# A change to a kernel

A Trainium2 kernel in raw Bass. Each change is traced through the code before it is run; then its result is given, and at the end why.

## The inputs

From the reference program:

~~~python
kernel_name = 'mk_flamingo_gated_d4_seqx_r8_d86fb1'
~~~

The reference program's inputs, by name, type and shape:

~~~text
x: float32 [1, 1024, 128]
ctx_1024: float32 [1, 6404, 128]
mask_Bx1x1xS2_if1: int32 [1, 1, 1, 6404]
mask_Bx1x1xS2_ik0: int32 [1, 1, 1, 6404]
mask_BxS2_bf0: bool [1, 6404]
g_xattn: float32 [4]
g_ffn: float32 [4]
L0_xattn_Wq: float32 [128, 128]
L0_xattn_bq: float32 [128]
L0_xattn_Wk: float32 [128, 128]
L0_xattn_bk: float32 [128]
L0_xattn_Wv: float32 [128, 128]
L0_xattn_bv: float32 [128]
L0_xattn_Wo: float32 [128, 128]
L0_xattn_bo: float32 [128]
L0_ffn_gate_w: float32 [16, 128]
L0_ffn_expert_bias: float32 [16]
L0_ffn_w_gate: float32 [16, 128, 128]
L0_ffn_w_up: float32 [16, 128, 128]
L0_ffn_w_down: float32 [16, 128, 128]
L0_ffn_shared_gate_w: float32 [128, 128]
L0_ffn_shared_up_w: float32 [128, 128]
L0_ffn_shared_down_w: float32 [128, 128]
L1_xattn_wq: float32 [128, 128]
L1_xattn_bq: float32 [128]
L1_xattn_wk: float32 [128, 128]
L1_xattn_bk: float32 [128]
L1_xattn_wv: float32 [128, 128]
L1_xattn_bv: float32 [128]
L1_xattn_wo: float32 [128, 128]
L1_xattn_bo: float32 [128]
L1_ffn_W_in: float32 [128, 512]
L1_ffn_b_in: float32 [512]
L1_ffn_W_out: float32 [512, 128]
L1_ffn_b_out: float32 [128]
L2_xattn_Wq: float32 [128, 128]
L2_xattn_bq: float32 [128]
L2_xattn_Wk: float32 [128, 128]
L2_xattn_bk: float32 [128]
L2_xattn_Wv: float32 [128, 128]
L2_xattn_bv: float32 [128]
L2_xattn_Wo: float32 [128, 128]
L2_xattn_bo: float32 [128]
L2_ffn_Wqkv: float32 [6, 128, 3072]
L2_ffn_q_scale: float32 [6, 64]
L2_ffn_k_scale: float32 [6, 64]
L2_ffn_Wo: float32 [6, 1024, 128]
L2_ffn_ln_g: float32 [6, 128]
L2_ffn_ln_b: float32 [6, 128]
L2_ffn_W1: float32 [6, 128, 682]
L2_ffn_b1: float32 [6, 682]
L2_ffn_W2: float32 [6, 341, 128]
L2_ffn_b2: float32 [6, 128]
L3_xattn_Wq: float32 [128, 128]
L3_xattn_bq: float32 [128]
L3_xattn_Wkv: float32 [128, 256]
L3_xattn_bkv: float32 [256]
L3_xattn_Wout: float32 [128, 128]
L3_xattn_bout: float32 [128]
L3_ffn_router_w: float32 [128, 8]
L3_ffn_w1: float32 [8, 128, 352]
L3_ffn_w3: float32 [8, 128, 352]
L3_ffn_w2: float32 [8, 352, 128]
~~~

## The kernel

This version passes the check below. Parts that the changes do not touch are left out, as marked.

~~~python
from contextlib import ExitStack
import numpy as np
import concourse.bass as bass
from concourse import mybir
ALU = mybir.AluOpType
ACT = mybir.ActivationFunctionType
AX = mybir.AxisListType.X
F32 = mybir.dt.float32
BF16 = mybir.dt.bfloat16
I32 = mybir.dt.int32
ds = bass.ds
P = 128
D = 128
N = 1024
NT = N // P
H = 16
HD = D // H
# ... lines 18 to 32 stand in the diff
NEG1 = -1e30
LOWEST = -3e38
EPS = 1e-5
QC = 512
NQC = N // QC
G = 4
# ... lines 39 to 43 left out
VW = HD + 1
class Memory:
    def __init__(self, nc, ctx, tag):
        self.nc, self.ctx, self.tag, self.sems = nc, ctx, tag, []
        ctx.callback(self.clear)
    def sb(self, name, shape, dt=F32):
        return self.ctx.enter_context(self.nc.sbuf_tensor(f"{self.tag}_{name}", shape, dt))
    def ps(self, name, shape, dt=F32):
        return self.ctx.enter_context(self.nc.psum_tensor(f"{self.tag}_{name}", shape, dt))
    def sem(self, name):
        self.sems.append(self.nc.alloc_semaphore(f"{self.tag}_{name}"))
        return self.sems[-1]
# ... lines 56 to 59 left out
def chain(eng, sem):
    count = [0]
    def link(ins):
        count[0] += 1
        ins.then_inc(sem, 1)
        eng.wait_ge(sem, count[0])
    return link
def settle(eng, sem):
    eng.sem_inc(sem, 1)
# ... lines 69 to 72 left out
        block = ctx.enter_context(nc.Block())
        @block.gpsimd
        def _(pool):
            pool.memset(ident[:, :], 0.0).then_inc(zeroed, 1)
            pool.wait_ge(zeroed, 1)
            pool.affine_select(out=ident[:, :], in_=ident[:, :], compare_op=ALU.not_equal, fill=1.0,
                               base=0, pattern=[[-1, P]], channel_multiplier=1)
# ... lines 80 to 82 left out
        loaded = m.sem("loaded")
        block = ctx.enter_context(nc.Block())
        @block.sync
        def _(sp):
            sp.dma_start(xs[:, :, :], x[0].rearrange("(t p) d -> p t d", p=P)).then_inc(loaded, 16)
            sp.wait_ge(loaded, 16)
def store_rows(nc, xs, out):
    with ExitStack() as ctx:
        m = Memory(nc, ctx, "storex")
        stored = m.sem("stored")
        block = ctx.enter_context(nc.Block())
        @block.sync
# ... lines 95 to 274 stand in the diff
        stats, aggr = m.sb("stats", [P, NT, 6]), m.sb("aggr", [P, NT, 2])
        eps, std, rstd = m.sb("eps", [P, 1]), m.sb("std", [P, NT, 1]), m.sb("rstd", [P, NT, 1])
        xn = m.sb("xn", [P, NT, D])
        tp = m.ps("tp", [P, NT, P])
        step, var_ready, std_ready = m.sem("step"), m.sem("var_ready"), m.sem("std_ready")
        normed, turned = m.sem("normed"), m.sem("turned")
        block = ctx.enter_context(nc.Block())
# ... lines 282 to 297 left out
        def _(act):
            act.wait_ge(var_ready, 1)
            act.activation(std[:, :, :], aggr[:, :, 1:2], ACT.Sqrt, bias=eps[:, 0:1]).then_inc(std_ready, 1)
            for half in range(2):
                act.wait_ge(turned, half + 1)
                act.copy(xT[:, half * 512:(half + 1) * 512],
                         tp[:, half * 4:half * 4 + 4, :].rearrange("p t c -> p (t c)"))
        @block.tensor
        def _(pe):
            for t in range(NT):
                pe.wait_ge(normed, t + 1)
                last = pe.transpose(tp[:, t, :], xn[:, t, :], ident[:, :])
                if t % 4 == 3:
                    last.then_inc(turned, 1)
def queries(nc, xT, wq, bq, scale, qst, tag):
    with ExitStack() as ctx:
# ... lines 314 to 320 stand in the diff
                                             m.sem("ready"), m.sem("stored"))
        aux_ready = m.sem("aux_ready")
        block = ctx.enter_context(nc.Block())
        @block.sync
        def _(sp):
            sp.dma_start(w[:, :], wq).then_inc(loaded, 16)
# ... lines 327 to 336 stand in the diff
            pool.memset(aux[:, :, 1, :], 0.0).then_inc(aux_ready, 1)
        @block.tensor
        def _(pe):
            pe.wait_ge(loaded, 32)
            for half in range(2):
                last = pe.matmul(ps[:, half * 512:(half + 1) * 512], w[:, :], xT[:, half * 512:(half + 1) * 512],
                                 start=True, stop=True)
            last.then_inc(done, 1)
        @block.vector
        def _(dve):
            link = chain(dve, step)
# ... lines 348 to 363 stand in the diff
    W = 192
    NW = KPAD // W
    CT = CH // W
    UNITS = H * NT
    LINKS = 2 * ROUNDS - 1
    SLACK = 5e-7
    FLOOR = 100.0
# ... lines 371 to 377 stand in the diff
        work = m.sb("work", [P, NW, 8])
        best = m.sb("best", [P, 4, TOPK])
        edge = m.sb("edge", [P, 2, UNITS])
        ones, eighth, flag = m.sb("ones", [P, 1]), m.sb("eighth", [P, 1]), m.sb("flag", [P, 2])
# ... lines 382 to 385 left out
        k_loaded = [m.sem(f"k_loaded{i}") for i in range(2)]
        settled, dve_settled = m.sem("settled"), m.sem("dve_settled")
        scored, copied, rows_free = m.sem("scored"), m.sem("copied"), m.sem("rows_free")
        cand_ready, merged, flagged, counted = m.sem("cand_ready"), m.sem("merged"), m.sem("flagged"), m.sem("counted")
        decided, searched, step = m.sem("decided"), m.sem("searched"), m.sem("step")
        eighth_ready = m.sem("eighth_ready")
        block = ctx.enter_context(nc.Block())
# ... lines 393 to 400 stand in the diff
            load(1, 1)
            with sp.Fori(1, H // 2) as hp:
                for par in range(2):
                    sp.wait_ge(scored, hp * (2 * NT * NCH) + (par - 1) * NT * NCH)
                    load(hp * 2 + par, par)
        @block.tensor
        def _(pe):
            def count_flags():
                pe.matmul(flags[:, :], flag[:, 0:1], ones[:, :], start=True, stop=False)
# ... lines 410 to 417 stand in the diff
                            unit = hp * (2 * NT) + t2 * 2 + (par * NT + half)
                            for c in range(NCH):
                                pe.wait_ge(copied, unit * NCH + (c + 1))
                                settle(pe, settled)
# ... lines 422 to 427 left out
                        pe.wait_ge(flagged, hp * (2 * NT) + t2 * 2 + (par * NT + 2))
# ... lines 429 to 526 left out
def set_shift(nc, top, qst, ident, tag):
    with ExitStack() as ctx:
        m = Memory(nc, ctx, tag)
        neg, rest = m.sb("neg", [P, P]), m.sb("rest", [P, P])
        parts = m.sb("parts", [P, 3, P], BF16)
        tp = m.ps("tp", [P, P])
        turned, step, ready, stored = m.sem("turned"), m.sem("step"), m.sem("ready"), m.sem("stored")
        block = ctx.enter_context(nc.Block())
        @block.tensor
        def _(pe):
            pe.transpose(tp[:, :], top[:, :], ident[:, :]).then_inc(turned, 1)
        @block.vector
        def _(dve):
            link = chain(dve, step)
            dve.wait_ge(turned, 1)
            link(dve.tensor_scalar(neg[:, :], tp[:, :], -1.0, None, ALU.mult))
            link(dve.tensor_copy(parts[:, 0, :], neg[:, :]))
            link(dve.tensor_tensor(rest[:, :], neg[:, :], parts[:, 0, :], ALU.subtract))
            link(dve.tensor_copy(parts[:, 1, :], rest[:, :]))
            dve.tensor_tensor(parts[:, 2, :], rest[:, :], parts[:, 1, :], ALU.subtract).then_inc(ready, 1)
        @block.sync
        def _(sp):
            sp.wait_ge(ready, 1)
            for i in range(3):
# ... lines 551 to 557 stand in the diff
    SLOTS = 3
    PROBS = 3
    HEADS_AT = 3
    with ExitStack() as ctx:
        m = Memory(nc, ctx, tag)
        kg = [m.sb(f"kg{i}", [P, 2, KPAD], BF16) for i in range(2)]
# ... lines 564 to 572 left out
        kg_loaded, qb_loaded = ([m.sem(f"{n}_loaded{i}") for i in range(2)] for n in ("kg", "qb"))
# ... lines 574 to 577 left out
        block = ctx.enter_context(nc.Block())
        @block.sync
# ... lines 580 to 588 stand in the diff
                    sp.dma_start(qb[u % 2][64 * (j % 2):64 * (j % 2) + ROWS, j // 2, :],
                                 qst[g * G + j, 0:ROWS, qc * QC:(qc + 1) * QC]).then_inc(qb_loaded[u % 2], 16)
            load_queries(0)
            load_keys(0)
            sp.dma_start(v_all[:, :, :, :], vst_l).then_inc(v_loaded, 16)
# ... lines 594 to 601 left out
        def _(pe):
            def scores(n):
                tile, pair = n // 2, n % 2
# ... lines 605 to 611 stand in the diff
                    rows = slice(64 * half, 64 * half + ROWS)
                    last = pe.matmul(score[n % SLOTS][:, half, :], kg[u // NQC % 2][rows, pair, k * P:(k + 1) * P],
                                     qb[u % 2][rows, pair, :], start=True, stop=True)
# ... lines 615 to 670 left out
        def _(dve):
            def heads(u):
# ... lines 673 to 677 left out
                dve.tensor_tensor(
                    att[:, qc * QT:(qc + 1) * QT, g * (G * HD):(g + 1) * (G * HD)].rearrange("p i (j d) -> p i j d", d=HD),
                    out[:, :, :, 0:HD], rden[:, :, :, :].to_broadcast([P, QT, G, HD]), ALU.mult).then_inc(att_ready, 1)
            dve.memset(lower[:, :], -LOWER).then_inc(cleared, 1)
            dve.memset(zeros[:, :], 0.0).then_inc(cleared, 1)
            for tile in range(TILES):
# ... lines 684 to 688 left out
                                             op1=ALU.mult).then_inc(kept, 1)
# ... lines 690 to 696 stand in the diff
    CW = 494
    NC = -(-S2 // CW)
# ... lines 699 to 703 left out
    with ExitStack() as ctx:
        m = Memory(nc, ctx, tag)
        kg = [m.sb(f"kg{i}", [P, 2, KPAD], BF16) for i in range(2)]
# ... lines 707 to 711 left out
        partial, neg, rest = m.sb("partial", [P, 2, ITEMS, NC]), m.sb("neg", [P, ITEMS]), m.sb("rest", [P, ITEMS])
# ... lines 713 to 717 left out
        row = [m.ps(f"row{i}", [P, QC]) for i in range(3)]
        kg_loaded, qn_loaded = ([m.sem(f"{n}_loaded{i}") for i in range(2)] for n in ("kg", "qn"))
# ... lines 720 to 724 left out
        block = ctx.enter_context(nc.Block())
# ... lines 726 to 737 left out
        @block.sync
# ... lines 739 to 747 stand in the diff
                    sp.dma_start(qn[u % 2][64 * (j % 2):64 * (j % 2) + ROWS, j // 2, :],
                                 qst[g * G + j, 0:ROWS, qc * QC:(qc + 1) * QC]).then_inc(qn_loaded[u % 2], 16)
# ... lines 750 to 752 left out
            sp.dma_start(v_all[:, :, :, :], vst_l).then_inc(v_loaded, 16)
# ... lines 754 to 762 left out
        def _(pe):
            def row_fills(tile, pairs):
                for n in pairs:
# ... lines 766 to 772 stand in the diff
                    for half in range(2):
                        u, item, c = (n + half) // FILLS, (n + half) % FILLS // (2 * NC), (n + half) % (2 * NC) // 2
                        pair, i = item // QT, item % QT
                        rows = slice(64 * half, 64 * half + ROWS)
# ... lines 777 to 926 left out
        w, bias, gt = m.sb("w", [P, D]), m.sb("bias", [P, D]), m.sb("gt", [P, 1])
# ... lines 928 to 932 left out
        loaded, gate_ready, turned, aT_ready, done, step = (
            m.sem("loaded"), m.sem("gate_ready"), m.sem("turned"), m.sem("aT_ready"), m.sem("done"), m.sem("step"))
        block = ctx.enter_context(nc.Block())
        @block.sync
        def _(sp):
            sp.dma_start(w[:, :], wo).then_inc(loaded, 16)
            sp.dma_start(bias[:, :], bo.partition_broadcast(P)).then_inc(loaded, 16)
            sp.dma_start(gt[:, :], gate.partition_broadcast(P)).then_inc(loaded, 16)
# ... lines 941 to 954 left out
        def _(act):
            act.wait_ge(loaded, 48)
            act.activation(th[:, :], gt[:, :], ACT.Tanh).then_inc(gate_ready, 1)
            for half in range(2):
                act.wait_ge(turned, half + 1)
                act.copy(aT[:, half * 4:half * 4 + 4, :], tp[:, half * 4:half * 4 + 4, :]).then_inc(aT_ready, 1)
# ... lines 961 to 971 left out
def route_sigmoid(nc, xT, gate_w, bias, ident, comb, tag):
    E, ROUTE_SCALE = L0_E, 2.826
# ... lines 974 to 981 left out
        one = m.sb("one", [1, N])
        logit, tp = m.ps("logit", [P, NT, E]), m.ps("tp", [E, N])
        loaded, logits_done, scores_ready, step, ready, turned, out_ready, stored = (
            m.sem("loaded"), m.sem("logits_done"), m.sem("scores_ready"), m.sem("step"), m.sem("ready"),
            m.sem("turned"), m.sem("out_ready"), m.sem("stored"))
        block = ctx.enter_context(nc.Block())
        @block.sync
        def _(sp):
            sp.dma_start(w[:, :], gate_w).then_inc(loaded, 16)
            sp.dma_start(b[:, :], bias.partition_broadcast(P)).then_inc(loaded, 16)
            sp.wait_ge(out_ready, 2)
            sp.dma_start(comb[0:E, :], combT[:, :]).then_inc(stored, 16)
            sp.dma_start(comb[E:E + 1, :], one[:, :]).then_inc(stored, 16)
            sp.wait_ge(stored, 32)
# ... lines 996 to 1006 left out
        def _(act):
            act.wait_ge(logits_done, 1)
            act.activation(score[:, :, :], logit[:, :, :], ACT.Sigmoid).then_inc(scores_ready, 1)
            act.wait_ge(turned, 1)
            act.copy(combT[:, :], tp[:, :]).then_inc(out_ready, 1)
# ... lines 1012 to 1031 left out
def route_top2(nc, xT, router_w, ident, comb, tag):
    E, DUMMY = L3_E, -3e38
# ... lines 1034 to 1037 left out
        best, two = m.sb("best", [P, NT, 8]), m.sb("two", [P, NT, 8])
# ... lines 1039 to 1041 left out
        ps, tp = m.ps("ps", [P, NT, E]), m.ps("tp", [E, N])
        loaded, logits_done, step, diff_ready, ex_ready, ready, turned, out_ready, stored = (
            m.sem("loaded"), m.sem("logits_done"), m.sem("step"), m.sem("diff_ready"), m.sem("ex_ready"),
            m.sem("ready"), m.sem("turned"), m.sem("out_ready"), m.sem("stored"))
        block = ctx.enter_context(nc.Block())
        @block.sync
        def _(sp):
            sp.dma_start(w[:, :], router_w).then_inc(loaded, 16)
            sp.wait_ge(out_ready, 1)
            sp.dma_start(comb[0:E, :], combT[:, :]).then_inc(stored, 16)
            sp.wait_ge(stored, 16)
# ... lines 1053 to 1063 left out
        def _(act):
            act.wait_ge(diff_ready, 1)
            act.activation(ex[:, :, :], diff[:, :, :], ACT.Exp).then_inc(ex_ready, 1)
            act.wait_ge(turned, 1)
            act.copy(combT[:, :], tp[:, :]).then_inc(out_ready, 1)
# ... lines 1069 to 1091 left out
def experts(nc, xT, comb, w_gate, w_up, w_down, E, C, yT, tag):
    S = 2 * C
    HALF = N // 2
# ... lines 1095 to 1107 left out
        loaded = [m.sem(f"loaded{i}") for i in range(2)]
# ... lines 1109 to 1112 left out
        block = ctx.enter_context(nc.Block())
# ... lines 1114 to 1190 left out
        loaded, gate_ready, turned = m.sem("loaded"), m.sem("gate_ready"), m.sem("turned")
        block = ctx.enter_context(nc.Block())
        @block.sync
        def _(sp):
            sp.dma_start(gt[:, :], gate.partition_broadcast(P)).then_inc(loaded, 16)
        @block.scalar
        def _(act):
            act.wait_ge(loaded, 16)
            act.activation(th[:, :], gt[:, :], ACT.Tanh).then_inc(gate_ready, 1)
        @block.tensor
        def _(pe):
            for t in range(NT):
                last = pe.transpose(tp[:, t, :], yT[:, t * P:(t + 1) * P], ident[:, :])
                if t % 4 == 3:
                    last.then_inc(turned, 1)
        @block.vector
        def _(dve):
            dve.wait_ge(gate_ready, 1)
            for t in range(NT):
                if t % 4 == 0:
                    dve.wait_ge(turned, t // 4 + 1)
                dve.scalar_tensor_tensor(out=xs[:, t, :], in0=tp[:, t, :], scalar=th[:, 0:1], in1=xs[:, t, :],
                                         op0=ALU.mult, op1=ALU.add)
ROUND = 12582912.0
def quantized_ffn(nc, xT, w_inT, b_in, w_out, b_out, ident, yT, tag):
    F = 512
    C, HALF = F // P, N // 2
# ... lines 1218 to 1224 left out
        ones = m.sb("ones", [1, P])
        xmax, row, xstep, xmul, xall = (m.sb("xmax", [P, 1]), m.sb("row", [1, 1]), m.sb("xstep", [P, 2]),
                                        m.sb("xmul", [P, 2]), m.sb("xall", [P, 1]))
# ... lines 1228 to 1234 left out
        hp = m.ps("hp", [P, 2, HALF])
        yp = m.ps("yp", [P, 2, HALF])
        loaded, step, asked, given, hid_ready, hp_ready, y_ready, ready = (
            m.sem("loaded"), m.sem("step"), m.sem("asked"), m.sem("given"), m.sem("hid_ready"),
            m.sem("hp_ready"), m.sem("y_ready"), m.sem("ready"))
        block = ctx.enter_context(nc.Block())
        @block.sync
        def _(sp):
            sp.dma_start(wi[:, :, :], w_inT.rearrange("(c p) d -> p c d", p=P)).then_inc(loaded, 16)
            sp.dma_start(wo[:, :, :], w_out.rearrange("(c p) d -> p c d", p=P)).then_inc(loaded, 16)
            sp.dma_start(bi[:, :], b_in).then_inc(loaded, 16)
            sp.dma_start(bo[:, :], b_out.unsqueeze(1)).then_inc(loaded, 16)
# ... lines 1247 to 1326 left out
        def _(act):
            act.wait_ge(loaded, 64)
            for c in range(C):
                for half in range(2):
                    act.wait_ge(hp_ready, 2 * c + half + 1)
                    act.activation(hid[:, c, half * HALF:(half + 1) * HALF], hp[:, half, :], ACT.Gelu,
                                   bias=bi[:, c:c + 1], scale=fs[:, c:c + 1]).then_inc(hid_ready, 1)
DEPTH = 6
LH, LD = 16, 64
PAIRS = LH // 2
WIN = 32
TQ = P - WIN
# ... lines 1339 to 1342 left out
def local_transformer(nc, zT, a, ident):
    HALF = N // 2
# ... lines 1345 to 1347 left out
    with ExitStack() as ctx:
# ... lines 1349 to 1359 left out
        wv, wo = m.sb("wv", [P, LH * LD]), m.sb("wo", [P, PAIRS, D])
# ... lines 1361 to 1383 left out
        block = ctx.enter_context(nc.Block())
# ... lines 1385 to 1650 left out
        def _(dve):
# ... lines 1652 to 1707 left out
            for layer in range(DEPTH):
# ... lines 1709 to 1760 left out
                for half in range(2):
                    cols = slice(half * HALF, (half + 1) * HALF)
                    dve.scalar_tensor_tensor(out=zT[:, cols], in0=bank[6 + half], scalar=bias2[:, layer:layer + 1],
                                             in1=zT[:, cols], op0=ALU.add, op1=ALU.add).then_inc(S["z_ready"], 1)
def rotary_tables():
# ... lines 1766 to 1771 left out
    power = (t - f(N // 2)) / f(WIN // 2)
    scale = base[None, :] ** power[:, None]
    freqs, scale = (np.concatenate([v, v], -1).T.astype(f) for v in (freqs, scale))
    sign = np.where(np.arange(LD) < LD // 2, -1.0, 1.0).astype(f)[:, None]
# ... lines 1776 to 1782 stand in the diff
    comb = nc.dram_tensor("comb", (L0_E + 1, N), F32, kind="Internal").ap()
    score_scale = [1.0 / np.sqrt(D)] + 3 * [1.0 / np.sqrt(HD)]
    with ExitStack() as ctx:
        m = Memory(nc, ctx, "g")
        ident, xs, xT = m.sb("ident", [P, P]), m.sb("xs", [P, NT, D]), m.sb("xT", [P, N])
        def attention(l):
            with ExitStack() as stage:
                s = Memory(nc, stage, f"x{l}")
                top, att = s.sb("top", [P, H * NT]), s.sb("att", [P, NT, D])
# ... lines 1792 to 1802 stand in the diff
                s = Memory(nc, stage, f"y{l}")
                norm_transpose(nc, xs, ident, xT, f"nf{l}")
                y = xT if l == 2 else s.sb("yT", [P, N])
# ... lines 1806 to 1814 left out
                    experts(nc, xT, comb, a["f3_wg"], a["f3_wu"], a["f3_wd"], L3_E, L3_C, y, "e3")
# ... lines 1816 to 1825 stand in the diff
        store_rows(nc, xs, out)
def host_layout(i):
    pad = KPAD - S2
# ... lines 1829 to 1832 left out
    m3 = np.pad(np.asarray(i["mask_BxS2_bf0"]).reshape(-1), (0, pad), constant_values=True).astype(np.int32)
    a["mask3"] = m3
    a["mask3t"] = f(m3.reshape(KT, P).T)
    valid = (np.arange(KPAD) < S2).astype(np.float32)
# ... lines 1837 to 1889 left out
~~~

## The check

Each version is built for the chip and then run in the instruction-level simulator with its race detector on. The run must end, and the outputs must be finite and agree with the reference within bounds. A version can fail by a data race, a semaphore race, a deadlock, NaN or inf, wrong values, a read of memory that it has not written, or a refusal by the build. The simulator fills memory that was never written with NaN and refuses most reads of bytes that still belong to an earlier tile. The race detector takes semaphore waits and drains, with what follows from them, as order. Queue order serves between TensorE's matmuls and transposes, except in the row-tile case below; on another engine it does not order a compute instruction's write after an earlier compute instruction's read, whatever the distance. It also counts as data races, when nothing orders them, two engines on one PSUM bank and 32-partition quadrant, reads included; two matmuls from different row tiles of one tiling mode into one bank and quadrant; and two Pool instructions in which different Q7 cores both read or both write the same 16 partitions, the cores being counted from each operand's start partition. A wait on an engine's compute instruction covers its earlier compute instructions. Most reads of SBUF or PSUM bytes last written under another tensor's name are refused, padding included.

## Change 1, to the kernel above

~~~diff
--- before.py
+++ after.py
@@ -18,15 +18,11 @@
 S2 = 6404
 KT = -(-S2 // P)
 KPAD = KT * P
-TB = 3
-NB = KT // TB
-BK = TB * P
-assert NB * TB == KT
 LAYERS = 4
-K_PARTS = (0, 1, 2, 0, 1, 0)
-Q_PARTS = (0, 0, 0, 1, 1, 2)
-NPROD = len(K_PARTS)
-AUX = NPROD * HD
+PARTS = 3
+KROWS = PARTS * HD
+PRODUCTS = ((0, 3), (1, 2), (2, 1))
+AUX = sum(n for _, n in PRODUCTS) * HD
 ROWS = AUX + 6
 HROWS = 64
 NEG0 = -1e20
@@ -95,180 +91,172 @@
         def _(sp):
             sp.dma_start(out[0].rearrange("(t p) d -> p t d", p=P), xs[:, :, :]).then_inc(stored, 16)
             sp.wait_ge(stored, 16)
-def mask_rows(nc, mask0, mask1, mask3, padneg, kmask, kst):
+def load_key_rows(sp, dst, kst_h, kmask_l, sem):
+    row = 0
+    for _, n in PRODUCTS:
+        sp.dma_start(dst[row:row + n * HD, :].rearrange("(d s) c -> d s c", s=n),
+                     kst_h.rearrange("(d s) c -> d s c", s=PARTS)[:, 0:n, :]).then_inc(sem, 16)
+        row += n * HD
+    sp.dma_start(dst[AUX:ROWS, :], kmask_l).then_inc(sem, 16)
+KEY_LOADS = 16 * (len(PRODUCTS) + 1)
+def context_keys_values(nc, a, kmask, kst, vst):
+    CB = 4 * P
+    NCB = -(-KPAD // CB)
     with ExitStack() as ctx:
-        m = Memory(nc, ctx, "mask")
-        m0, m1 = m.sb("m0", [KT, P], I32), m.sb("m1", [KT, P], I32)
-        m3 = m.sb("m3", [KT, P], I32)
+        m = Memory(nc, ctx, "kv")
+        m0, m1, mk3 = (m.sb(n, [KT, P], I32) for n in ("m0", "m1", "mk3"))
         add = m.sb("add", [KT, LAYERS, P])
-        mid, low = m.sb("mid", [KT, LAYERS, P]), m.sb("low", [KT, LAYERS, P])
-        rows = m.sb("rows", [KT, LAYERS, 6, P], BF16)
-        loaded, step, rows_ready = m.sem("loaded"), m.sem("step"), m.sem("rows_ready")
-        rows_stored, copied = m.sem("rows_stored"), m.sem("copied")
+        amid, alow = m.sb("amid", [KT, LAYERS, P]), m.sb("alow", [KT, LAYERS, P])
+        arows = m.sb("arows", [KT, LAYERS, 6, P], BF16)
+        c_all = m.sb("c_all", [P, KPAD])
+        wk_sb, wv_sb = m.sb("wk", [P, LAYERS, D]), m.sb("wv", [P, LAYERS, D])
+        bk_sb, bv_sb = m.sb("bk", [P, LAYERS]), m.sb("bv", [P, LAYERS, D])
+        valid, valid3, m3, keep3 = (m.sb("valid", [P, KT]), m.sb("valid3", [P, KT]),
+                                    m.sb("m3", [P, KT], I32), m.sb("keep3", [P, KT]))
+        kf, rest = [m.sb(f"kf{i}", [P, LAYERS, CB]) for i in range(2)], m.sb("rest", [P, LAYERS, CB])
+        parts = [m.sb(f"parts{i}", [P, LAYERS, PARTS, CB], BF16) for i in range(2)]
+        va = [m.sb(f"va{i}", [P, LAYERS, 4, H, VW]) for i in range(2)]
+        kps = [m.ps(f"kps{i}", [P, CB]) for i in range(LAYERS)]
+        vps = [m.ps(f"vps{i}", [P, LAYERS, D]) for i in range(4)]
+        masks_loaded, weights_loaded, valid_loaded = (m.sem("masks_loaded"), m.sem("weights_loaded"),
+                                                      m.sem("valid_loaded"))
+        ctx_loaded = [m.sem(f"ctx_loaded{i}") for i in range(NCB)]
+        step, rows_ready, rows_stored, keep_ready, valid_ready = (
+            m.sem("step"), m.sem("rows_ready"), m.sem("rows_stored"), m.sem("keep_ready"), m.sem("valid_ready"))
+        keys_done, keys_out, values_done, values_out = (m.sem("keys_done"), m.sem("keys_out"), m.sem("values_done"),
+                                                        m.sem("values_out"))
+        rest_ready, mid_ready, low_ready, ones_ready = (m.sem("rest_ready"), m.sem("mid_ready"), m.sem("low_ready"),
+                                                        m.sem("ones_ready"))
+        keys_stored, values_stored = ([m.sem(f"{n}_stored{i}") for i in range(2)] for n in ("keys", "values"))
         block = ctx.enter_context(nc.Block())
+        def width(b):
+            return min(CB, KPAD - b * CB)
+        def tiles(b):
+            return width(b) // P
         @block.sync
         def _(sp):
-            sp.dma_start(m0[:, :], mask0.rearrange("(t p) -> t p", p=P)).then_inc(loaded, 16)
-            sp.dma_start(m1[:, :], mask1.rearrange("(t p) -> t p", p=P)).then_inc(loaded, 16)
-            sp.dma_start(m3[:, :], mask3.rearrange("(t p) -> t p", p=P)).then_inc(loaded, 16)
-            sp.dma_start(add[:, 2, :], padneg.rearrange("(t p) -> t p", p=P)).then_inc(loaded, 16)
+            for layer in range(LAYERS):
+                sp.dma_start(wk_sb[:, layer, :], a[f"wk{layer}"]).then_inc(weights_loaded, 16)
+            for b in range(2):
+                cols = slice(b * CB, b * CB + width(b))
+                sp.dma_start(c_all[:, cols], a["ctxT"][:, cols]).then_inc(ctx_loaded[b], 16)
+            for layer in range(LAYERS):
+                sp.dma_start(bk_sb[:, layer:layer + 1], a[f"bk{layer}"].unsqueeze(1)).then_inc(weights_loaded, 16)
+                sp.dma_start(wv_sb[:, layer, :], a[f"wv{layer}"]).then_inc(weights_loaded, 16)
+                sp.dma_start(bv_sb[:, layer, :], a[f"bv{layer}"].partition_broadcast(P)).then_inc(weights_loaded, 16)
+            sp.dma_start(valid[:, :], a["valid"]).then_inc(valid_loaded, 16)
+            sp.dma_start(m3[:, :], a["mask3t"]).then_inc(valid_loaded, 16)
+            sp.dma_start(m0[:, :], a["mask0"].rearrange("(t p) -> t p", p=P)).then_inc(masks_loaded, 16)
+            sp.dma_start(m1[:, :], a["mask1"].rearrange("(t p) -> t p", p=P)).then_inc(masks_loaded, 16)
+            sp.dma_start(mk3[:, :], a["mask3"].rearrange("(t p) -> t p", p=P)).then_inc(masks_loaded, 16)
+            sp.dma_start(add[:, 2, :], a["padneg"].rearrange("(t p) -> t p", p=P)).then_inc(masks_loaded, 16)
+            for b in range(2, NCB):
+                cols = slice(b * CB, b * CB + width(b))
+                sp.dma_start(c_all[:, cols], a["ctxT"][:, cols]).then_inc(ctx_loaded[b], 16)
+            for b in range(NCB):
+                par, n = b % 2, width(b)
+                sp.wait_ge(low_ready, b + 1)
+                for layer in range(LAYERS):
+                    sp.dma_start(kst[layer, :, :, b * CB:b * CB + n].rearrange("h (d s) c -> (h d) s c", s=PARTS),
+                                 parts[par][:, layer, :, 0:n]).then_inc(keys_stored[par], 16)
+                sp.wait_ge(values_out, b * 4 + tiles(b))
+                sp.wait_ge(ones_ready, b + 1)
+                for layer in range(LAYERS):
+                    sp.dma_start(vst[layer, :, b * 4:b * 4 + tiles(b), :, :],
+                                 va[par][:, layer, 0:tiles(b), :, :]).then_inc(values_stored[par], 16)
             sp.wait_ge(rows_ready, 1)
             for layer in range(LAYERS):
                 sp.dma_start(kmask[layer].rearrange("r (t c) -> t r c", c=P),
-                             rows[:, layer, :, :]).then_inc(rows_stored, 16)
+                             arows[:, layer, :, :]).then_inc(rows_stored, 16)
             sp.wait_ge(rows_stored, 16 * LAYERS)
-            for layer in range(LAYERS):
-                for i in range(6):
-                    sp.dma_start(kst[layer, :, :, AUX + i, :], kmask[layer, i].rearrange(
-                        "(b c) -> b c", c=BK).unsqueeze(1).to_broadcast([NB, H, BK])).then_inc(copied, 16)
-            sp.wait_ge(copied, 16 * 6 * LAYERS)
+            for par in range(2):
+                sp.wait_ge(keys_stored[par], 16 * LAYERS * ((NCB + 1 - par) // 2))
+                sp.wait_ge(values_stored[par], 16 * LAYERS * ((NCB + 1 - par) // 2))
+        @block.tensor
+        def _(pe):
+            pe.wait_ge(weights_loaded, 16 * 4 * LAYERS)
+            for b in range(NCB):
+                n = width(b)
+                pe.wait_ge(ctx_loaded[b], 16)
+                for layer in range(LAYERS):
+                    if b:
+                        pe.wait_ge(keys_out, (b - 1) * LAYERS + layer + 1)
+                    pe.matmul(kps[layer][:, 0:n], wk_sb[:, layer, :], c_all[:, b * CB:b * CB + n], start=True,
+                              stop=True).then_inc(keys_done, 1)
+                for t in range(tiles(b)):
+                    if b:
+                        pe.wait_ge(values_out, (b - 1) * 4 + t + 1)
+                    pe.matmul(vps[t][:, :, :].rearrange("p l d -> p (l d)"),
+                              c_all[:, b * CB + t * P:b * CB + (t + 1) * P],
+                              wv_sb[:, :, :].rearrange("p l d -> p (l d)"), start=True,
+                              stop=True).then_inc(values_done, 1)
+        @block.scalar
+        def _(act):
+            act.wait_ge(weights_loaded, 16 * 4 * LAYERS)
+            for b in range(NCB):
+                par, n = b % 2, width(b)
+                if b >= 2:
+                    act.wait_ge(rest_ready, b - 1)
+                    act.wait_ge(low_ready, b - 1)
+                    act.wait_ge(keys_stored[par], 16 * LAYERS * (b // 2))
+                for layer in range(LAYERS):
+                    act.wait_ge(keys_done, b * LAYERS + layer + 1)
+                    act.activation(kf[par][:, layer, 0:n], kps[layer][:, 0:n], ACT.Identity,
+                                   bias=bk_sb[:, layer:layer + 1])
+                    act.activation(parts[par][:, layer, 0, 0:n], kps[layer][:, 0:n], ACT.Identity,
+                                   bias=bk_sb[:, layer:layer + 1]).then_inc(keys_out, 1)
+        @block.gpsimd
+        def _(pool):
+            pool.wait_ge(valid_ready, 1)
+            for b in range(NCB):
+                par, n = b % 2, width(b)
+                if b >= 2:
+                    pool.wait_ge(values_stored[par], 16 * LAYERS * (b // 2))
+                for layers, flag in ((slice(0, 3), valid), (slice(3, 4), valid3)):
+                    count = layers.stop - layers.start
+                    last = pool.tensor_copy(
+                        va[par][:, layers, 0:tiles(b), :, HD],
+                        flag[:, b * 4:b * 4 + tiles(b)].unsqueeze(1).unsqueeze(3).to_broadcast([P, count, tiles(b), H]))
+                last.then_inc(ones_ready, 1)
+                pool.wait_ge(rest_ready, b + 1)
+                pool.tensor_copy(parts[par][:, :, 1, 0:n], rest[:, :, 0:n]).then_inc(mid_ready, 1)
         @block.vector
         def _(dve):
-            link = chain(dve, step)
-            link(dve.memset(rows[:, :, :, :], 1.0))
-            dve.wait_ge(loaded, 64)
-            link(dve.tensor_scalar(add[:, 0, :], m0[:, :], 0.0, NEG0, ALU.is_equal, ALU.mult))
-            link(dve.tensor_scalar(add[:, 1, :], m1[:, :], NEG1, None, ALU.mult))
-            link(dve.tensor_scalar(add[:, 3, :], m3[:, :], NEG1, None, ALU.mult))
-            link(dve.tensor_copy(rows[:, :, 0, :], add[:, :, :]))
-            link(dve.tensor_tensor(mid[:, :, :], add[:, :, :], rows[:, :, 0, :], ALU.subtract))
-            link(dve.tensor_copy(rows[:, :, 2, :], mid[:, :, :]))
-            link(dve.tensor_tensor(low[:, :, :], mid[:, :, :], rows[:, :, 2, :], ALU.subtract))
-            dve.tensor_copy(rows[:, :, 4, :], low[:, :, :]).then_inc(rows_ready, 1)
-def context_keys_values(nc, ctxT, wk, bk, wv, bv, valid, mask3t, kst, vst):
-    with ExitStack() as ctx:
-        m = Memory(nc, ctx, "kv")
-        c_all = m.sb("c_all", [P, KPAD])
-        cur = [m.sb(f"cur{i}", [P, BK]) for i in range(2)]
-        wk_sb, wv_sb = m.sb("wk", [P, LAYERS, D]), m.sb("wv", [P, LAYERS * D])
-        bk_sb, bv_sb = m.sb("bk", [P, LAYERS]), m.sb("bv", [P, LAYERS * D])
-        valid_sb, valid3, m3, keep3 = (m.sb("valid", [P, KT]), m.sb("valid3", [P, KT]),
-                                       m.sb("m3", [P, KT], I32), m.sb("keep3", [P, KT]))
-        ones = m.sb("ones", [P, TB, H])
-        kf, rest = [m.sb(f"kf{i}", [P, LAYERS, BK]) for i in range(2)], m.sb("rest", [P, LAYERS, BK])
-        parts = [m.sb(f"parts{i}", [P, LAYERS, NPROD, BK], BF16) for i in range(2)]
-        va = [m.sb(f"va{i}", [P, LAYERS, TB, H, VW]) for i in range(2)]
-        kps, vps = m.ps("kps", [P, LAYERS, 512]), m.ps("vps", [P, TB, 512])
-        loaded, setup, pool_settled = m.sem("loaded"), m.sem("setup"), m.sem("pool_settled")
-        cur_ready, keys_done, values_done = m.sem("cur_ready"), m.sem("keys_done"), m.sem("values_done")
-        keys_out, rest_ready, mid_ready, low_ready = (m.sem("keys_out"), m.sem("rest_ready"),
-                                                      m.sem("mid_ready"), m.sem("low_ready"))
-        va_ready = m.sem("va_ready")
-        keys_stored, values_stored = ([m.sem(f"{n}_stored{i}") for i in range(2)] for n in ("keys", "values"))
-        parts_free, va_free = m.sem("parts_free"), m.sem("va_free")
-        KEY_STORES = 16 * LAYERS
-        VALUE_STORES = 16 * LAYERS
-        LOADS = 16 * (4 * LAYERS + 3)
-        block = ctx.enter_context(nc.Block())
-        def blocks(eng, one_block):
-            with eng.Fori(0, NB // 2) as i:
-                for par in range(2):
-                    one_block(i * 2 + par, i, par)
-            one_block(NB - 1, NB // 2, 0)
-        @block.sync
-        def _(sp):
-            sp.dma_start(c_all[:, :], ctxT).then_inc(loaded, 16)
-            for layer in range(LAYERS):
-                sp.dma_start(wk_sb[:, layer, :], wk[layer]).then_inc(loaded, 16)
-                sp.dma_start(wv_sb[:, layer * D:(layer + 1) * D], wv[layer]).then_inc(loaded, 16)
-                sp.dma_start(bk_sb[:, layer:layer + 1], bk[layer].unsqueeze(1)).then_inc(loaded, 16)
-                sp.dma_start(bv_sb[:, layer * D:(layer + 1) * D],
-                             bv[layer].partition_broadcast(P)).then_inc(loaded, 16)
-            sp.dma_start(valid_sb[:, :], valid).then_inc(loaded, 16)
-            sp.dma_start(m3[:, :], mask3t).then_inc(loaded, 16)
-            sp.sem_inc(parts_free, 1)
-            sp.sem_inc(va_free, 1)
-            sp.sem_inc(keys_stored[1], KEY_STORES)
-            sp.sem_inc(values_stored[1], VALUE_STORES)
-            def one_block(b, i, par):
-                sp.wait_ge(low_ready, b + 1)
-                for layer in range(LAYERS):
-                    dst = kst[layer, ds(b, 1), :, 0:AUX, :].rearrange("o h (d s) c -> (o h) d (s c)", s=NPROD)
-                    sp.dma_start(dst, parts[par][:, layer, :, :].rearrange("p s c -> p (s c)")).then_inc(
-                        keys_stored[par], 16)
-                sp.wait_ge(va_ready, b + 2)
-                for layer in range(LAYERS):
-                    dst = vst[layer, :, ds(b * TB, TB), :, :].rearrange("p t h w -> p (t h w)")
-                    sp.dma_start(dst, va[par][:, layer, :, :, :].rearrange("p t h w -> p (t h w)")).then_inc(
-                        values_stored[par], 16)
-                sp.wait_ge(keys_stored[1 - par], KEY_STORES * (i + 1))
-                sp.sem_inc(parts_free, 1)
-                sp.wait_ge(values_stored[1 - par], VALUE_STORES * (i + 1))
-                sp.sem_inc(va_free, 1)
-            blocks(sp, one_block)
-            sp.wait_ge(keys_stored[0], KEY_STORES * (NB // 2 + 1))
-            sp.wait_ge(values_stored[0], VALUE_STORES * (NB // 2 + 1))
-        @block.tensor
-        def _(pe):
-            pe.wait_ge(loaded, LOADS)
-            pe.sem_inc(va_ready, 1)
-            def one_block(b, i, par):
-                pe.wait_ge(cur_ready, b + 1)
-                pe.wait_ge(keys_out, b + 1)
-                for layer in range(LAYERS):
-                    last = pe.matmul(kps[:, layer, 0:BK], wk_sb[:, layer, :], cur[par][:, :], start=True, stop=True)
-                last.then_inc(keys_done, 1)
-                pe.wait_ge(va_ready, b + 1)
-                for t in range(TB):
-                    last = pe.matmul(vps[:, t, :], cur[par][:, t * P:(t + 1) * P], wv_sb[:, :], start=True, stop=True)
-                last.then_inc(values_done, 1)
-            blocks(pe, one_block)
-        @block.scalar
-        def _(act):
-            act.wait_ge(loaded, LOADS)
-            act.sem_inc(keys_out, 1)
-            def one_block(b, i, par):
-                act.wait_ge(keys_done, b + 1)
-                act.wait_ge(parts_free, b + 1)
-                for layer in range(LAYERS):
-                    act.activation(kf[par][:, layer, :], kps[:, layer, 0:BK], ACT.Identity,
-                                   bias=bk_sb[:, layer:layer + 1])
-                    last = act.activation(parts[par][:, layer, 0, :], kps[:, layer, 0:BK], ACT.Identity,
-                                          bias=bk_sb[:, layer:layer + 1])
-                last.then_inc(keys_out, 1)
-            blocks(act, one_block)
-        @block.gpsimd
-        def _(pool):
-            def one_block(b, i, par):
-                pool.wait_ge(rest_ready, b + 1)
-                settle(pool, pool_settled)
-                pool.tensor_copy(parts[par][:, :, 1, :], rest[:, :, :]).then_inc(mid_ready, 1)
-            blocks(pool, one_block)
-        @block.vector
-        def _(dve):
-            link = chain(dve, setup)
-            dve.wait_ge(loaded, LOADS)
-            link(dve.tensor_scalar(keep3[:, :], m3[:, :], 0.0, None, ALU.is_equal))
-            link(dve.tensor_tensor(valid3[:, :], keep3[:, :], valid_sb[:, :], ALU.mult))
-            link(dve.memset(ones[:, :, :], 1.0))
-            dve.tensor_copy(cur[0][:, :], c_all[:, 0:BK]).then_inc(cur_ready, 1)
-            def one_block(b, i, par):
-                if not isinstance(b, int):
-                    dve.tensor_copy(cur[1 - par][:, :], c_all[:, ds(b * BK + BK, BK)]).then_inc(cur_ready, 1)
-                dve.wait_ge(keys_out, b + 2)
-                dve.tensor_tensor(rest[:, :, :], kf[par][:, :, :], parts[par][:, :, 0, :],
+            def masks():
+                link = chain(dve, step)
+                link(dve.memset(arows[:, :, :, :], 1.0))
+                dve.wait_ge(masks_loaded, 64)
+                link(dve.tensor_scalar(add[:, 0, :], m0[:, :], 0.0, NEG0, ALU.is_equal, ALU.mult))
+                link(dve.tensor_scalar(add[:, 1, :], m1[:, :], NEG1, None, ALU.mult))
+                link(dve.tensor_scalar(add[:, 3, :], mk3[:, :], NEG1, None, ALU.mult))
+                link(dve.tensor_copy(arows[:, :, 0, :], add[:, :, :]))
+                link(dve.tensor_tensor(amid[:, :, :], add[:, :, :], arows[:, :, 0, :], ALU.subtract))
+                link(dve.tensor_copy(arows[:, :, 2, :], amid[:, :, :]))
+                link(dve.tensor_tensor(alow[:, :, :], amid[:, :, :], arows[:, :, 2, :], ALU.subtract))
+                dve.tensor_copy(arows[:, :, 4, :], alow[:, :, :]).then_inc(rows_ready, 1)
+            dve.wait_ge(valid_loaded, 32)
+            dve.tensor_scalar(keep3[:, :], m3[:, :], 0.0, None, ALU.is_equal).then_inc(keep_ready, 1)
+            dve.wait_ge(keep_ready, 1)
+            dve.tensor_tensor(valid3[:, :], keep3[:, :], valid[:, :], ALU.mult).then_inc(valid_ready, 1)
+            dve.wait_ge(weights_loaded, 16 * 4 * LAYERS)
+            for b in range(NCB):
+                par, n = b % 2, width(b)
+                dve.wait_ge(keys_out, (b + 1) * LAYERS)
+                dve.tensor_tensor(rest[:, :, 0:n], kf[par][:, :, 0:n], parts[par][:, :, 0, 0:n],
                                   ALU.subtract).then_inc(rest_ready, 1)
-                dve.tensor_copy(parts[par][:, :, 3, :], parts[par][:, :, 0, :])
-                dve.tensor_copy(parts[par][:, :, 5, :], parts[par][:, :, 0, :])
+                if b >= 2:
+                    dve.wait_ge(values_stored[par], 16 * LAYERS * (b // 2))
+                for t in range(tiles(b)):
+                    dve.wait_ge(values_done, b * 4 + t + 1)
+                    dve.scalar_tensor_tensor(
+                        out=va[par][:, :, t, :, 0:HD], in0=bv_sb[:, :, :].rearrange("p l (h d) -> p l h d", h=H),
+                        scalar=valid[:, b * 4 + t:b * 4 + t + 1],
+                        in1=vps[t][:, :, :].rearrange("p l (h d) -> p l h d", h=H),
+                        op0=ALU.mult, op1=ALU.add).then_inc(values_out, 1)
                 dve.wait_ge(mid_ready, b + 1)
-                dve.tensor_copy(parts[par][:, :, 4, :], parts[par][:, :, 1, :])
-                dve.tensor_tensor(parts[par][:, :, 2, :], rest[:, :, :], parts[par][:, :, 1, :],
+                dve.tensor_tensor(parts[par][:, :, 2, 0:n], rest[:, :, 0:n], parts[par][:, :, 1, 0:n],
                                   ALU.subtract).then_inc(low_ready, 1)
-                dve.wait_ge(values_done, b + 1)
-                dve.wait_ge(va_free, b + 1)
-                for t in range(TB):
-                    for layer in range(LAYERS):
-                        dve.scalar_tensor_tensor(
-                            out=va[par][:, layer, t, :, 0:HD],
-                            in0=bv_sb[:, layer * D:(layer + 1) * D].rearrange("p (h d) -> p h d", h=H),
-                            scalar=valid_sb[:, ds(b * TB + t, 1)],
-                            in1=vps[:, t, layer * D:(layer + 1) * D].rearrange("p (h d) -> p h d", h=H),
-                            op0=ALU.mult, op1=ALU.add)
-                        last = dve.tensor_scalar(va[par][:, layer, t, :, HD:VW], ones[:, t, :].unsqueeze(2),
-                                                 (valid3 if layer == 3 else valid_sb)[:, ds(b * TB + t, 1)],
-                                                 None, ALU.mult)
-                last.then_inc(va_ready, 1)
-            blocks(dve, one_block)
+            masks()
 def norm_transpose(nc, xs, ident, xT, tag):
     with ExitStack() as ctx:
         m = Memory(nc, ctx, tag)
@@ -314,7 +302,7 @@
         m = Memory(nc, ctx, tag)
         w, bias = m.sb("w", [P, D]), m.sb("bias", [P, 1])
         qf, rest = m.sb("qf", [P, N]), m.sb("rest", [P, N])
-        parts = m.sb("parts", [P, NPROD, N], BF16)
+        parts = m.sb("parts", [P, PARTS, N], BF16)
         aux = m.sb("aux", [H, 3, 2, N], BF16)
         ps = m.ps("ps", [P, N])
         loaded, done, step, ready, stored = (m.sem("loaded"), m.sem("done"), m.sem("step"),
@@ -327,10 +315,14 @@
             sp.dma_start(bias[:, :], bq.unsqueeze(1)).then_inc(loaded, 16)
             sp.wait_ge(aux_ready, 2)
             sp.dma_start(qst[:, AUX:ROWS, :], aux[:, :, :, :].rearrange("h a b n -> h (a b) n")).then_inc(stored, 16)
-            sp.wait_ge(ready, 1)
-            sp.dma_start(qst[:, 0:AUX, :].rearrange("h (d s) n -> h d (s n)", s=NPROD),
-                         parts[:, :, :].rearrange("p s n -> p (s n)")).then_inc(stored, 16)
-            sp.wait_ge(stored, 32)
+            row = 0
+            for part, n in PRODUCTS:
+                sp.wait_ge(ready, part + 1)
+                for s in range(n):
+                    sp.dma_start(qst[:, row:row + n * HD, :].rearrange("h (d s) n -> h d s n", s=n)[:, :, s, :],
+                                 parts[:, part, :]).then_inc(stored, 16)
+                row += n * HD
+            sp.wait_ge(stored, 16 * 7)
         @block.gpsimd
         def _(pool):
             pool.memset(aux[:, :, 0, :], 1.0).then_inc(aux_ready, 1)
@@ -348,16 +340,15 @@
             dve.wait_ge(loaded, 32)
             dve.wait_ge(done, 1)
             link(dve.tensor_scalar(qf[:, :], ps[:, :], bias[:, 0:1], scale, ALU.add, ALU.mult))
-            link(dve.tensor_copy(parts[:, 0, :], qf[:, :]))
-            dve.tensor_copy(parts[:, 1, :], parts[:, 0, :])
-            dve.tensor_copy(parts[:, 2, :], parts[:, 0, :])
+            dve.tensor_copy(parts[:, 0, :], qf[:, :]).then_inc(ready, 1)
+            dve.wait_ge(ready, 1)
             link(dve.tensor_tensor(rest[:, :], qf[:, :], parts[:, 0, :], ALU.subtract))
-            link(dve.tensor_copy(parts[:, 3, :], rest[:, :]))
-            dve.tensor_copy(parts[:, 4, :], parts[:, 3, :])
-            dve.tensor_tensor(parts[:, 5, :], rest[:, :], parts[:, 3, :], ALU.subtract).then_inc(ready, 1)
+            dve.tensor_copy(parts[:, 1, :], rest[:, :]).then_inc(ready, 1)
+            dve.wait_ge(ready, 2)
+            dve.tensor_tensor(parts[:, 2, :], rest[:, :], parts[:, 1, :], ALU.subtract).then_inc(ready, 1)
 TOPK = 32
 ROUNDS = TOPK // 8
-def row_threshold(nc, kst_l, qst, top, ident, tag):
+def row_threshold(nc, kst_l, kmask_l, qst, top, ident, tag):
     BANKS = 3
     CH = BANKS * 512
     NCH = -(-KPAD // CH)
@@ -371,7 +362,7 @@
     assert NW * W == KPAD and CT * W == CH and 4 * LINKS + 3 < NW
     with ExitStack() as ctx:
         m = Memory(nc, ctx, tag)
-        kb = [m.sb(f"kb{i}", [ROWS, NB, BK], BF16) for i in range(2)]
+        kb = [m.sb(f"kb{i}", [ROWS, KPAD], BF16) for i in range(2)]
         qb = [m.sb(f"qb{i}", [ROWS, N], BF16) for i in range(2)]
         rows = [m.sb(f"rows{i}", [P, KPAD]) for i in range(4)]
         cand = [m.sb(f"cand{i}", [P, NW, 8]) for i in range(2)]
@@ -393,8 +384,7 @@
         @block.sync
         def _(sp):
             def load(h, par):
-                sp.dma_start(kb[par][:, :, :], kst_l[:, ds(h, 1), 0:ROWS, :].rearrange(
-                    "b o r c -> (o r) b c")).then_inc(k_loaded[par], 16)
+                load_key_rows(sp, kb[par], kst_l[ds(h, 1), :, :].rearrange("o r c -> (o r) c"), kmask_l, k_loaded[par])
                 sp.dma_start(qb[par][:, :], qst[ds(h, 1), 0:ROWS, :].rearrange(
                     "o r n -> (o r) n")).then_inc(k_loaded[par], 16)
             load(0, 0)
@@ -410,8 +400,8 @@
                 pe.matmul(flags[:, :], flag[:, 1:2], ones[:, :], start=False, stop=True).then_inc(counted, 1)
             with pe.Fori(0, H // 2) as hp:
                 for par in range(2):
-                    keys = kb[par][:, :, :].rearrange("r b c -> r (b c)")
-                    pe.wait_ge(k_loaded[par], hp * 32 + 32)
+                    keys = kb[par]
+                    pe.wait_ge(k_loaded[par], hp * (KEY_LOADS + 16) + (KEY_LOADS + 16))
                     settle(pe, settled)
                     with pe.Fori(0, NT // 2) as t2:
                         for half in range(2):
@@ -551,7 +541,7 @@
                 sp.dma_start(qst[:, AUX + 2 * i + 1, :].rearrange("h (t c) -> h t c", c=P),
                              parts[:, i, :]).then_inc(stored, 16)
             sp.wait_ge(stored, 48)
-def attend_to_top(nc, kst_l, vst_l, qst, ident, att, tag):
+def attend_to_top(nc, kst_l, kmask_l, vst_l, qst, ident, att, tag):
     UNITS = NG * NQC
     QT = QC // P
     TILES = UNITS * KT
@@ -580,9 +570,8 @@
         def _(sp):
             def load_keys(g):
                 for j in range(G):
-                    sp.dma_start(kg[g % 2][64 * (j % 2):64 * (j % 2) + ROWS, j // 2, :].rearrange(
-                        "r (b c) -> r b c", c=BK), kst_l[:, g * G + j, 0:ROWS, :].rearrange("b r c -> r b c")).then_inc(
-                            kg_loaded[g % 2], 16)
+                    load_key_rows(sp, kg[g % 2][64 * (j % 2):64 * (j % 2) + ROWS, j // 2, :], kst_l[g * G + j], kmask_l,
+                                  kg_loaded[g % 2])
             def load_queries(u):
                 g, qc = u // NQC, u % NQC
                 for j in range(G):
@@ -605,7 +594,7 @@
                 u, k = tile // KT, tile % KT
                 if pair == 0 and k == 0:
                     pe.wait_ge(qb_loaded[u % 2], 64 * (u // 2 + 1))
-                    pe.wait_ge(kg_loaded[u // NQC % 2], 64 * (u // NQC // 2 + 1))
+                    pe.wait_ge(kg_loaded[u // NQC % 2], G * KEY_LOADS * (u // NQC // 2 + 1))
                 if n >= SLOTS:
                     pe.wait_ge(kept, n - SLOTS + 1)
                 for half in range(2):
@@ -690,7 +679,7 @@
                 if tile % KT == HEADS_AT and tile > KT:
                     heads(tile // KT - 1)
             heads(UNITS - 1)
-def attend_with_max(nc, kst_l, vst_l, qst, ident, att, tag):
+def attend_with_max(nc, kst_l, kmask_l, vst_l, qst, ident, att, tag):
     UNITS = NG * NQC
     QT = QC // P
     ITEMS = G * QT
@@ -739,9 +728,8 @@
         def _(sp):
             def load_keys(g):
                 for j in range(G):
-                    sp.dma_start(kg[g % 2][64 * (j % 2):64 * (j % 2) + ROWS, j // 2, :].rearrange(
-                        "r (b c) -> r b c", c=BK), kst_l[:, g * G + j, 0:ROWS, :].rearrange("b r c -> r b c")).then_inc(
-                            kg_loaded[g % 2], 16)
+                    load_key_rows(sp, kg[g % 2][64 * (j % 2):64 * (j % 2) + ROWS, j // 2, :], kst_l[g * G + j], kmask_l,
+                                  kg_loaded[g % 2])
             def load_queries(u):
                 g, qc = u // NQC, u % NQC
                 for j in range(G):
@@ -766,7 +754,7 @@
                     if n % FILLS == 0:
                         u = n // FILLS
                         pe.wait_ge(qn_loaded[u % 2], 64 * (u // 2 + 1))
-                        pe.wait_ge(kg_loaded[u // NQC % 2], 64 * (u // NQC // 2 + 1))
+                        pe.wait_ge(kg_loaded[u // NQC % 2], G * KEY_LOADS * (u // NQC // 2 + 1))
                     use = bank_use(n, tile)
                     if use >= 2:
                         pe.wait_ge(reduced, use - 1)
@@ -1776,7 +1764,7 @@
     cos, sin = np.cos(freqs), np.sin(freqs) * sign
     return np.stack([cos * scale * f(8.0), sin * scale * f(8.0), cos / scale, sin / scale]).astype(f)
 def program(nc, a, out):
-    kst = nc.dram_tensor("kst", (LAYERS, NB, H, HROWS, BK), BF16, kind="Internal").ap()
+    kst = nc.dram_tensor("kst", (LAYERS, H, KROWS, KPAD), BF16, kind="Internal").ap()
     kmask = nc.dram_tensor("kmask", (LAYERS, 6, KPAD), BF16, kind="Internal").ap()
     vst = nc.dram_tensor("vst", (LAYERS, P, KT, H, VW), F32, kind="Internal").ap()
     qst = nc.dram_tensor("qst", (H, HROWS, N), BF16, kind="Internal").ap()
@@ -1792,11 +1780,11 @@
                 norm_transpose(nc, xs, ident, xT, f"n{l}")
                 queries(nc, xT, a[f"wq{l}"], a[f"bq{l}"], float(score_scale[l]), qst, f"q{l}")
                 if l == 2:
-                    row_threshold(nc, kst[l], qst, top, ident, f"m{l}")
+                    row_threshold(nc, kst[l], kmask[l], qst, top, ident, f"m{l}")
                     set_shift(nc, top, qst, ident, f"s{l}")
-                    attend_to_top(nc, kst[l], vst[l], qst, ident, att, f"a{l}")
+                    attend_to_top(nc, kst[l], kmask[l], vst[l], qst, ident, att, f"a{l}")
                 else:
-                    attend_with_max(nc, kst[l], vst[l], qst, ident, att, f"a{l}")
+                    attend_with_max(nc, kst[l], kmask[l], vst[l], qst, ident, att, f"a{l}")
                 project(nc, att, a[f"wo{l}"], a[f"bo{l}"], a["g_xattn"][l:l + 1], xs, ident, f"p{l}")
         def feed_forward(l):
             with ExitStack() as stage:
@@ -1816,10 +1804,7 @@
                 add_gated(nc, y, a["g_ffn"][l:l + 1], xs, ident, f"u{l}")
         make_identity(nc, ident)
         load_rows(nc, a["x"], xs)
-        mask_rows(nc, a["mask0"], a["mask1"], a["mask3"], a["padneg"], kmask, kst)
-        context_keys_values(nc, a["ctxT"], [a[f"wk{l}"] for l in range(4)], [a[f"bk{l}"] for l in range(4)],
-                            [a[f"wv{l}"] for l in range(4)], [a[f"bv{l}"] for l in range(4)], a["valid"],
-                            a["mask3t"], kst, vst)
+        context_keys_values(nc, a, kmask, kst, vst)
         for l in range(LAYERS):
             attention(l)
             feed_forward(l)
~~~

### Trace

1. The hunks, in order.
 - Constants: NB, BK and NPROD go. PARTS=3, KROWS=24, PRODUCTS and AUX=(3+2+1)*8=48 come in, with ROWS=54 as before. KT=51 and KPAD=6528.
 - `mask_rows` is folded into `context_keys_values`, which is rewritten: CB=512, NCB=13, last width 384. It has new SBUF, four `kps`, four `vps` and new semaphores. `load_key_rows` is new.
 - `queries`: three parts, six stores, and `ready` counting to 3.
 - `row_threshold`: `kb` becomes flat, and its wait is in units of KEY_LOADS+16.
 - `attend_to_top` and `attend_with_max`: key loads and wait counts.
 - `program`: `kst` becomes (4,16,24,6528), and calls pass `kmask[l]`.

2. Counts in the loaders. KEY_LOADS=16*(3+1)=64. Each `load` in `row_threshold` adds 64+16=80 to `k_loaded[par]`, and `hp * (KEY_LOADS + 16) + (KEY_LOADS + 16)` gives 80, 160 and so on. Attention groups add 4*64=256, which matches `G * KEY_LOADS`. In `queries` the stores are 1 aux + 3 + 2 + 1 = 7, matching `16 * 7`. `ready` reaches part+1 in order, with DVE waiting at 1 and 2. These counts close.

3. Row matching. The rows of product (part, n) are d*n+s. The query side writes `parts[:, part, :]` to all n of them, and the key side loads parts 0..n-1. That gives six products: q0·k0,k1,k2; q1·k0,k1; q2·k0. This is the same set as the removed K_PARTS/Q_PARTS, so the sum is unchanged.

4. PSUM. `kps` is 4 x 2 KiB and `vps` is 4 x [4,128] fp32 = 4 x 2 KiB, eight banks in all. Can PE write a bank that ACT or DVE still reads? From b=1 it waits `keys_out >= (b-1)*4+layer+1`, which the second ACT read of that bank raises, and `values_out >= (b-1)*4+t+1`, which DVE's read raises. ACT handles the layer only after `keys_done`, and DVE the tile only after `values_done`. No bank is shared unordered. SBUF growth in this stage totals about 112 KiB beside under 10 KiB of globals, well below the limit.

5. Is there a cycle of waits? For b=0, PE runs keys and values, ACT raises `keys_out` to 4, DVE writes `rest`, and Pool waits `valid_ready`, then `rest_ready` 1, then raises `mid_ready` 1. DVE finishes values (`values_out` 4) and then low (`low_ready` 1), and SP stores. At b=2, ACT waits `low_ready` 1 and `keys_stored[0]` 64, both produced by block 0. At b=12, `values_out` must reach 12*4+3=51, which is what 12*4+3 increments give. The final waits are 64*7 and 64*6. No cycle appears.

6. `va` and `parts` slots. Pool writes column HD and DVE writes columns 0:HD, which are disjoint bytes. Both wait `values_stored[par]` from b=2, and SP waits both `values_out` and `ones_ready`. ACT rewrites `kf[par]` and part 0 after `rest_ready >= b-1`, `low_ready >= b-1` and `keys_stored[par]`. Pool's part 1 write follows `rest_ready >= b+1`, which follows `keys_out` and hence ACT's wait on the store. DVE's part 2 write inherits that too. These are ordered.

7. `rest` is a single buffer: `m.sb("rest", [P, LAYERS, CB])`. Per block, DVE writes `rest`, Pool reads it for mid, and DVE reads it in `dve.tensor_tensor(parts[par][:, :, 2, 0:n], rest[:, :, 0:n], ...).then_inc(low_ready, 1)`. The next block then writes `rest[:, :, 0:n]` again. What orders that write after both reads?
 - Pool's read at b-1: DVE waited `mid_ready >= b` before low(b-1), so it is ordered.
 - DVE's own low(b-1) read: the only wait before the write is `dve.wait_ge(keys_out, (b + 1) * LAYERS)`. DVE never waits on `low_ready`.

8. Does `keys_out` carry low(b-1) indirectly?
 - b=1: DVE waits `keys_out >= 8`. ACT's block 1 skips the `b >= 2` waits and needs only `keys_done`. PE's block 1 keys need `ctx_loaded[1]` and `keys_out` from block 0. PE's earlier block 0 values have no DVE wait. Nothing there follows low(0).
 - b=2: ACT waits `low_ready >= 1`, which is low(0), while low(1) is needed. `keys_stored[0] >= 64` covers block 0's store only. PE's earlier values of block 1 wait on `values_out` of block 0, before low(0).
 - b=12: ACT waits `low_ready >= 11`, covering blocks 0..10, but low(11) is needed.
 So the order is one block short on every trip. The removed code had it: ACT waited `parts_free >= b+1`, which SP raised only after waiting `low_ready >= b`, and DVE's wait `keys_out >= b+2` followed that.

9. Could queue order on VectorE serve? The check's detector does not let it order a write after an earlier read off TensorE. The Trainium skill's VectorE page warns that a same-engine read-after-write is not made safe by the flush and names a semaphore among what removes the stale read; its measurements, too, concern read after write. The two accesses cover the same bytes of `rest`, columns 0:512 of each layer (0:384 into the last block). No explicit drain lies between. This is an unordered pair from b=1 on, on every schedule.

10. `masks()` runs through `link` up to its last copy, and `arows`, `amid` and `alow` are not reused from block to block. `kmask` is stored after `rows_ready`, and the block's SP waits for `rows_stored` at 64. No fault there.

11. `load_key_rows` writes `dst[row:row + n * HD, :].rearrange("(d s) c -> d s c", s=n)`, an SBUF destination whose second dimension steps one partition for n=3 and n=2. The Trainium skill's DMA page says a non-leading dimension stepping whole partitions builds and runs but mis-addresses on the chip, so this is a second hazard. How the builder or simulator treats this form is not shown. It is first met in the first attention stage, after the context stage has run.

12. Weighing: the `rest` reuse is certain from block 1 of the first large stage and does not depend on timing. The partition-stepping load comes later and its treatment is uncertain: wrong values, or a refusal at build if a check exists. Counts, banks and waits elsewhere hold. The forecast is a data race on `rest`, between the low subtraction of one block and the residual subtraction of the next.

Verdict before the run: it fails with a data race (chance of passing: 8 in 100).

### Result

The version was refused by the build.

~~~text
AssertionError: scalar_tensor_tensor: out lowers to [[2304, 128], [576, 4], [9, 16], [1, 8]], which has 3 free dimensions of more than one element; the compiler back end takes at most two besides the partition dimension (contiguous dimensions merge: slice or rearrange the operand so that they do, or issue one scalar_tensor_tensor per outer index) (the compiler back end: "ScalarTensorTensor instruction requires 2D or 3D inputs")
  line 1872, in kernel: program(nc, args, out)
  line 1807, in program: context_keys_values(nc, a, kmask, kst, vst)
  line 223, in context_keys_values: @block.vector
  line 251, in _: dve.scalar_tensor_tensor(
~~~

## Trying a fix

The build stops at `scalar_tensor_tensor`. Change 1 writes all layers of a tile at once to `va[par][:, :, t, :, 0:HD]`. In a `va` buffer, H * VW = 16 * 9 = 144 and four tiles give 576: the output's free dimensions are [576, 4] for layers, [9, 16] for heads, [1, 8] for columns. Selecting `t` and dropping column HD leaves gaps, so none merge; two are allowed. The removed code issued one instruction per layer. Issuing per layer restores [9, 16] and [1, 8]; one `values_out` increment on the last layer keeps every count. No other printed `scalar_tensor_tensor` has this shape. Two faults queued behind the refusal are mended as well: steps 7 and 8 (`rest` needs a `low_ready` wait) and step 11 (the SBUF destination of `load_key_rows` must keep partitions in one dimension).

~~~diff
--- before.py
+++ after.py
@@ -95,5 +95,5 @@
     row = 0
     for _, n in PRODUCTS:
-        sp.dma_start(dst[row:row + n * HD, :].rearrange("(d s) c -> d s c", s=n),
+        sp.dma_start(dst[row:row + n * HD, :],
                      kst_h.rearrange("(d s) c -> d s c", s=PARTS)[:, 0:n, :]).then_inc(sem, 16)
         row += n * HD
@@ -243,4 +243,6 @@
                 par, n = b % 2, width(b)
                 dve.wait_ge(keys_out, (b + 1) * LAYERS)
+                if b:
+                    dve.wait_ge(low_ready, b)
                 dve.tensor_tensor(rest[:, :, 0:n], kf[par][:, :, 0:n], parts[par][:, :, 0, 0:n],
                                   ALU.subtract).then_inc(rest_ready, 1)
@@ -249,9 +251,12 @@
                 for t in range(tiles(b)):
                     dve.wait_ge(values_done, b * 4 + t + 1)
-                    dve.scalar_tensor_tensor(
-                        out=va[par][:, :, t, :, 0:HD], in0=bv_sb[:, :, :].rearrange("p l (h d) -> p l h d", h=H),
-                        scalar=valid[:, b * 4 + t:b * 4 + t + 1],
-                        in1=vps[t][:, :, :].rearrange("p l (h d) -> p l h d", h=H),
-                        op0=ALU.mult, op1=ALU.add).then_inc(values_out, 1)
+                    for layer in range(LAYERS):
+                        last = dve.scalar_tensor_tensor(
+                            out=va[par][:, layer, t, :, 0:HD],
+                            in0=bv_sb[:, layer, :].rearrange("p (h d) -> p h d", h=H),
+                            scalar=valid[:, b * 4 + t:b * 4 + t + 1],
+                            in1=vps[t][:, layer, :].rearrange("p (h d) -> p h d", h=H),
+                            op0=ALU.mult, op1=ALU.add)
+                    last.then_inc(values_out, 1)
                 dve.wait_ge(mid_ready, b + 1)
                 dve.tensor_tensor(parts[par][:, :, 2, 0:n], rest[:, :, 0:n], parts[par][:, :, 1, 0:n],
~~~

Each output now has two free dimensions, and `values_out` still rises once per tile. The `low_ready` wait at block b counts an increment that DVE has already issued, so it closes no cycle. The flat key destination walks d * n + s in the order of its three-dimensional source. That DMA has sides of unequal rank, as the removed `kst` stores had with the sides swapped. The rank rule and the left-out lines are the remaining risk; passing is likelier than not. Chance of passing: 75 in 100.

The patched version passed the check.

The run confirms that the three patched places together pass the build, the race detector and the value check; the patched version was not run on a chip. The per-layer instructions cure the refusal and give up only the single instruction over all layers. The `low_ready` wait and the flat key destination were not tested alone, so the need for either is not proven by a run. A second `rest` buffer, alternating with `par`, would by the waits of step 8 also order the reuse, since ACT's `low_ready >= b-1` covers block b-2.

## Why change 1 failed

The rule comes from the message: a `scalar_tensor_tensor` operand may keep at most two free dimensions of more than one element after contiguous ones merge. Before the change, the loop over layers protected these lines, since each instruction's output had only heads and elements.

On a chip. The build refuses this version, so no program exists and nothing reaches a chip.

The trace in hindsight. No step examined the operand shapes of `dve.scalar_tensor_tensor`. Step 6 looked at that write only for overlap with Pool's column and for slot order. The removed loop, which issued one instruction per layer, pointed at the change, but the limit of two is printed only in the message.

Steps 7 to 9 found `rest` rewritten with no wait on the previous block's `low_ready`. That reading holds in the code, and the patched version covers it with `low_ready >= b`, but as a failure it was never run. Step 12 then forecast a data race and considered a refusal by the build only for the later key load, so it missed the refusal in the first large stage.

Step 11's partition-stepping destination is flat in the patched version. No run shows how the check would have treated the stepped form.

To carry over. When a loop is folded into one `scalar_tensor_tensor`, write out each operand's steps and merge them: an 8-wide slice of 9-wide rows, or an unused tile index between layer and head, leaves separate free dimensions, and the compiler back end takes at most two.
